# First full version of a DLRM recommendation tower: embedding lookup (indirect gathers plus one-hot matmuls), windowed feature interaction and three-layer MLP, in Bass with hand-placed semaphores over four 512-row chunks

A Trainium2 kernel in raw Bass, reviewed for correctness before it was run.

## The reference

~~~python
import numpy as np
import jax
import jax.numpy as jnp
def _softmax(x, axis=-1):
    return jax.nn.softmax(x, axis=axis)
def _gelu(x):
    return jax.nn.gelu(x, approximate=True)
def _silu(x):
    return jax.nn.silu(x)
def _sigmoid(x):
    return jax.nn.sigmoid(x)
def _layernorm(x, axis=-1, eps=1e-05):
    m = jnp.mean(x, axis=axis, keepdims=True)
    v = jnp.var(x, axis=axis, keepdims=True)
    return (x - m) / jnp.sqrt(v + eps)
def _scatter_add(tgt, idx, src, axis=0):
    return tgt.at[idx].add(src)
def _segment_sum(src, seg, n):
    return jax.ops.segment_sum(src, seg, n)
kernel_name = 'mk_dlrm_tower_d1_rec_r8_2d8ee4'
def setup_inputs(seed: int=0):
    np.random.seed(seed)
    _w = jnp.asarray
    def _rec_inputs():
        import jax
        import jax.numpy as jnp
        _tk = jax.random.key(seed)
        dense_ctx = jax.random.normal(jax.random.fold_in(_tk, 190), (2048, 16), jnp.float32)
        ids = jnp.stack([jax.random.randint(jax.random.fold_in(_tk, 200 + f), (2048,), 0, v, jnp.int32) for f, v in enumerate([12500, 1250, 1250, 125000, 1000, 1250, 12500, 1000, 12500, 125000, 1000, 12500, 1250, 1000, 125000, 1000])], axis=1)
        tbl_0 = 0.05 * jax.random.normal(jax.random.fold_in(_tk, 500 + 0), (12500, 16), jnp.float32)
        tbl_1 = 0.05 * jax.random.normal(jax.random.fold_in(_tk, 500 + 1), (1250, 16), jnp.float32)
        tbl_2 = 0.05 * jax.random.normal(jax.random.fold_in(_tk, 500 + 2), (1250, 16), jnp.float32)
        tbl_3 = 0.05 * jax.random.normal(jax.random.fold_in(_tk, 500 + 3), (125000, 16), jnp.float32)
        tbl_4 = 0.05 * jax.random.normal(jax.random.fold_in(_tk, 500 + 4), (1000, 16), jnp.float32)
        tbl_5 = 0.05 * jax.random.normal(jax.random.fold_in(_tk, 500 + 5), (1250, 16), jnp.float32)
        tbl_6 = 0.05 * jax.random.normal(jax.random.fold_in(_tk, 500 + 6), (12500, 16), jnp.float32)
        tbl_7 = 0.05 * jax.random.normal(jax.random.fold_in(_tk, 500 + 7), (1000, 16), jnp.float32)
        tbl_8 = 0.05 * jax.random.normal(jax.random.fold_in(_tk, 500 + 8), (12500, 16), jnp.float32)
        tbl_9 = 0.05 * jax.random.normal(jax.random.fold_in(_tk, 500 + 9), (125000, 16), jnp.float32)
        tbl_10 = 0.05 * jax.random.normal(jax.random.fold_in(_tk, 500 + 10), (1000, 16), jnp.float32)
        tbl_11 = 0.05 * jax.random.normal(jax.random.fold_in(_tk, 500 + 11), (12500, 16), jnp.float32)
        tbl_12 = 0.05 * jax.random.normal(jax.random.fold_in(_tk, 500 + 12), (1250, 16), jnp.float32)
        tbl_13 = 0.05 * jax.random.normal(jax.random.fold_in(_tk, 500 + 13), (1000, 16), jnp.float32)
        tbl_14 = 0.05 * jax.random.normal(jax.random.fold_in(_tk, 500 + 14), (125000, 16), jnp.float32)
        tbl_15 = 0.05 * jax.random.normal(jax.random.fold_in(_tk, 500 + 15), (1000, 16), jnp.float32)
        _rk = jax.random.fold_in(_tk, 7)
        r_x0 = -0.000233584 + 0.999828 * jax.random.normal(jax.random.fold_in(_rk, 101), (2048, 39, 16), jnp.float32)
        W_top1 = 0.0606339 * jax.random.normal(jax.random.fold_in(_tk, 801), (272, 512), jnp.float32)
        W_top2 = 0.0441942 * jax.random.normal(jax.random.fold_in(_tk, 802), (512, 256), jnp.float32)
        W_top3 = 0.0625 * jax.random.normal(jax.random.fold_in(_tk, 803), (256, 1), jnp.float32)
        b_top1 = jnp.zeros((512,), jnp.float32)
        b_top2 = jnp.zeros((256,), jnp.float32)
        return (dense_ctx, ids, tbl_0, tbl_1, tbl_2, tbl_3, tbl_4, tbl_5, tbl_6, tbl_7, tbl_8, tbl_9, tbl_10, tbl_11, tbl_12, tbl_13, tbl_14, tbl_15, r_x0, W_top1, b_top1, W_top2, b_top2, W_top3)
    dense_ctx, ids, tbl_0, tbl_1, tbl_2, tbl_3, tbl_4, tbl_5, tbl_6, tbl_7, tbl_8, tbl_9, tbl_10, tbl_11, tbl_12, tbl_13, tbl_14, tbl_15, r_x0, W_top1, b_top1, W_top2, b_top2, W_top3 = _rec_inputs()
    def _L0_rec_setup():
        import jax, jax.numpy as jnp
        import numpy as np
        B, S, F, D, K = (1024, 16, 39, 16, 16)
        key = jax.random.key(seed)
        k1, k2, k3, k4, k5 = jax.random.split(key, 5)
        xl = jax.random.normal(k1, (B, S, D), dtype=jnp.float32)
        x0 = jax.random.normal(k2, (B, F, D), dtype=jnp.float32)
        w = jnp.broadcast_to(jnp.eye(D, dtype=jnp.float32), (K, D, D)) + 0.02 * jax.random.normal(k3, (K, D, D), dtype=jnp.float32)
        alpha = jnp.ones((S * F, K), dtype=jnp.float32) + 0.02 * jax.random.normal(k4, (S * F, K), dtype=jnp.float32)
        hv = jnp.ones((K, D, 1), dtype=jnp.float32) + 0.02 * jax.random.normal(k5, (K, D, 1), dtype=jnp.float32)
        return {'xl': xl, 'x0': x0, 'w': w, 'alpha': alpha, 'hv': hv}
    _L0_rec_all = _L0_rec_setup()
    _L0_rec_in = {k: v for k, v in _L0_rec_all.items() if k in ('w', 'alpha', 'hv')}
    del _L0_rec_all
    return {'dense_ctx': dense_ctx, 'ids': ids, 'tbl_0': tbl_0, 'tbl_1': tbl_1, 'tbl_2': tbl_2, 'tbl_3': tbl_3, 'tbl_4': tbl_4, 'tbl_5': tbl_5, 'tbl_6': tbl_6, 'tbl_7': tbl_7, 'tbl_8': tbl_8, 'tbl_9': tbl_9, 'tbl_10': tbl_10, 'tbl_11': tbl_11, 'tbl_12': tbl_12, 'tbl_13': tbl_13, 'tbl_14': tbl_14, 'tbl_15': tbl_15, 'r_x0': r_x0, 'W_top1': W_top1, 'b_top1': b_top1, 'W_top2': W_top2, 'b_top2': b_top2, 'W_top3': W_top3, 'L0_rec_w': _L0_rec_in['w'], 'L0_rec_alpha': _L0_rec_in['alpha'], 'L0_rec_hv': _L0_rec_in['hv']}
def reference(dense_ctx, ids, tbl_0, tbl_1, tbl_2, tbl_3, tbl_4, tbl_5, tbl_6, tbl_7, tbl_8, tbl_9, tbl_10, tbl_11, tbl_12, tbl_13, tbl_14, tbl_15, r_x0, W_top1, b_top1, W_top2, b_top2, W_top3, L0_rec_w, L0_rec_alpha, L0_rec_hv):
    import jax
    import jax.numpy as jnp
    def _L0_rec_ref(xl, x0, w, alpha, hv):
        import jax, jax.numpy as jnp
        import numpy as np
        B, S, F, D, K = (1024, 16, 39, 16, 16)
        b, s, d = xl.shape
        f = x0.shape[1]
        A = jnp.repeat(x0, s, axis=1)
        Bm = jnp.repeat(xl, f, axis=2).reshape(b, s * f, d)
        out = jnp.einsum('bnh,bnd,nk,khd,kd->bkh', A, Bm, alpha, w, hv[..., 0])
        return out
    e = jnp.stack([tbl_0[ids[:, 0]], tbl_1[ids[:, 1]], tbl_2[ids[:, 2]], tbl_3[ids[:, 3]], tbl_4[ids[:, 4]], tbl_5[ids[:, 5]], tbl_6[ids[:, 6]], tbl_7[ids[:, 7]], tbl_8[ids[:, 8]], tbl_9[ids[:, 9]], tbl_10[ids[:, 10]], tbl_11[ids[:, 11]], tbl_12[ids[:, 12]], tbl_13[ids[:, 13]], tbl_14[ids[:, 14]], tbl_15[ids[:, 15]]], axis=1)
    z = _L0_rec_ref(e, r_x0, L0_rec_w, L0_rec_alpha, L0_rec_hv)
    z = z.reshape(z.shape[0], -1)
    h = jnp.concatenate([z, dense_ctx], axis=1)
    h = jnp.maximum(h @ W_top1 + b_top1, 0.0)
    h = jnp.maximum(h @ W_top2 + b_top2, 0.0)
    y = h @ W_top3
    return y
_drawn_inputs = setup_inputs
def setup_inputs(seed=0):
    import zlib
    import numpy as np
    out = dict(_drawn_inputs(seed))
    spreads = {'b_top1': (0.0, 0.1), 'b_top2': (0.0, 0.1)}
    factors = {}
    for name, (base, spread) in spreads.items():
        noise = np.random.default_rng([zlib.crc32(name.encode()), seed]).standard_normal(out[name].shape)
        drawn = base * np.exp(spread * noise) if base else spread * noise
        out[name] = jnp.asarray(drawn.astype(out[name].dtype))
    for name, factor in factors.items():
        out[name] = (out[name] * factor).astype(out[name].dtype)
    return out
~~~

## The kernel

A first version; none has passed the check yet.

The kernel computes the interaction `einsum` without building the repeated tensors. For each field it keeps an eight-wide window of the flattened embedding, folds `alpha`, `w` and `hv` into one weight `m_w`, and contracts it on the PE with the product of transposed `x0` and the windowed embedding.
Five small tables per later chunk (nine in the first) are looked up with one-hot bf16 matmuls against a three-way bf16 split of the table. The remaining fields are gathered by indirect DMA.
Each chunk's table lookups are spread over the 40 interaction units of the chunk before it, and the MLP tower follows on PE and ScalarE.

~~~python
from contextlib import ExitStack
import concourse.bass as bass
from concourse import mybir
B, F, S, D, K = 2048, 39, 16, 16, 16
P = 128
BT = 4
CH = BT * P
NCH = B // CH
FT = (F + 7) // 8
HP = D // 2
CW = 8
ZW = 2 * K
VOCAB = [12500, 1250, 1250, 125000, 1000, 1250, 12500, 1000, 12500, 125000, 1000, 12500, 1250, 1000, 125000, 1000]
TP = 125
SMALL = [4, 7, 10, 13, 15, 1, 2, 5, 12]
N_FIRST = len(SMALL)
N_LATER = 5
KT = [VOCAB[f] // TP for f in SMALL]
KT_AT = [sum(KT[:n]) for n in range(len(SMALL))]
KT_ALL = sum(KT)
H1, H2 = 512, 256
UNITS = BT * FT * 2
SPAN = 36 // (N_LATER + 1)
def window_start(f):
    base, inner = WINDOWS[f // 8]
    return base + 13 * (f % 8 // 2) + inner * (f % 2)
def _windows():
    found = []
    for ft in range(FT):
        fs = range(8 * ft, min(8 * ft + 8, F))
        found.append(next((base, inner) for base in range(S * D) for inner in range(4, 9)
                          if all(0 <= 256 * f // F - (base + 13 * (f % 8 // 2) + inner * (f % 2))
                                 and (256 * f + 255) // F - (base + 13 * (f % 8 // 2) + inner * (f % 2)) < CW
                                 for f in fs)))
    return found
WINDOWS = _windows()
EC = max(window_start(f) for f in range(8 * FT)) + CW
def program(nc, t):
    fp32, bf16, fp16, i32 = mybir.dt.float32, mybir.dt.bfloat16, mybir.dt.float16, mybir.dt.int32
    ALU, ACT, AX = mybir.AluOpType, mybir.ActivationFunctionType, mybir.AxisListType
    gathered_first = [f for f in range(S) if f not in SMALL[:N_FIRST]]
    gathered_later = [f for f in range(S) if f not in SMALL[:N_LATER]]
    ctx = ExitStack()
    with ctx:
        def sb(name, shape, dt):
            return ctx.enter_context(nc.sbuf_tensor(name, shape, dt))
        def sem(name):
            return ctx.enter_context(nc.semaphore(name))
        banks = [ctx.enter_context(nc.psum_tensor(f"bank{n}", [P, 512], fp32)) for n in range(8)]
        x_bank, z_bank, o_bank, w_bank = banks[0:2], banks[2:4], banks[4:6], banks[6:8]
        ident = sb("ident", [P, P], fp32)
        tower = sb("tower", [P, 10 * CH], fp32)
        h1 = tower[:, 0:4 * CH].rearrange("p (a c) -> p a c", a=H1 // P)
        h2 = tower[:, 4 * CH:6 * CH].rearrange("p (a c) -> p a c", a=H2 // P)
        z_t = tower[:, 6 * CH:8 * CH].rearrange("p (a c) -> p a c", a=2)
        z = tower[:, 8 * CH:10 * CH].rearrange("p (a c) -> p a c", a=BT)
        windows_c = tower[:].rearrange("p (g d c) -> p g d c", g=FT, d=D)
        h_mask = sb("h_mask", [P, 2 * P], fp32)
        k_mask = sb("k_mask", [P, K], fp32)
        row_no = sb("row_no", [P, KT_ALL], fp32)
        alpha = sb("alpha", [P, FT, K], fp32)
        w_dk = sb("w_dk", [P, 2, D], fp32)
        hv_dk = sb("hv_dk", [P, 2, 1], fp32)
        v_dk = sb("v_dk", [P, 2, D], fp32)
        v_diag = sb("v_diag", [P, 2, 2 * P], fp32)
        ab = sb("ab", [P // 2, FT, 2 * P], fp32)
        ab_t = sb("ab_t", [P, FT, 2, P], fp32)
        m_w = sb("m_w", [P, FT, 2 * P], fp32)
        table = sb("table", [TP, KT_ALL, D], fp32)
        rest1 = sb("rest1", [TP, KT_ALL, D], fp32)
        rest2 = sb("rest2", [TP, KT_ALL, D], fp32)
        parts = sb("parts", [TP, KT_ALL, 3, D], bf16)
        ids_all = sb("ids_all", [P, B // P, S], i32)
        ids_now = sb("ids_now", [P, BT, S], i32)
        ids_flat = sb("ids_flat", [P, S * B // P], i32)
        ids_half = sb("ids_half", [P, S * B // P], fp16)
        ids_b = sb("ids_b", [TP, N_LATER, B], fp16)
        ids_b0 = sb("ids_b0", [TP, N_FIRST - N_LATER, CH], fp16)
        onehot = sb("onehot", [TP, 2, max(KT), CH], bf16)
        e = sb("e", [P, BT, EC], fp32)
        e_cols = sb("e_cols", [P, BT, FT * P], fp32)
        e_win = sb("e_win", [P, FT, CH], fp32)
        x0 = sb("x0", [P, 2, CW, FT * P], fp32)
        prod = sb("prod", [P, 2, 512], fp32)
        ctx_t = sb("ctx_t", [D, B], fp32)
        w1_z = sb("w1_z", [P, 2, H1], fp32)
        w1_c = sb("w1_c", [D, H1], fp32)
        w2 = sb("w2", [P, H1 // P, H2], fp32)
        w3 = sb("w3", [P, H2 // P, 1], fp32)
        b1 = sb("b1", [P, H1 // P], fp32)
        b2 = sb("b2", [P, H2 // P], fp32)
        y = sb("y", [P, B // P], fp32)
        y_rows = sb("y_rows", [B // P, P], fp32)
        in_ids = sem("in_ids")
        in_ids_flat = sem("in_ids_flat")
        ids_stored = sem("ids_stored")
        in_ids_b = sem("in_ids_b")
        in_small = sem("in_small")
        in_win = sem("in_win")
        in_tables = sem("in_tables")
        in_tower = sem("in_tower")
        in_x0 = [sem(f"in_x0_{slot}") for slot in range(2)]
        gathered = sem("gathered")
        out_stored = sem("out_stored")
        ids_cast = sem("ids_cast")
        padded = sem("padded")
        v_made = sem("v_made")
        v_spread = sem("v_spread")
        ab_summed = sem("ab_summed")
        ab_kept = sem("ab_kept")
        ab_turned = sem("ab_turned")
        ab_t_kept = sem("ab_t_kept")
        m_summed = sem("m_summed")
        m_kept = sem("m_kept")
        split = sem("split")
        rest_made = sem("rest_made")
        ids_copied = sem("ids_copied")
        hot_made = sem("hot_made")
        hot_used = sem("hot_used")
        rows_kept = sem("rows_kept")
        e_spread = sem("e_spread")
        win_turned = sem("win_turned")
        win_kept = sem("win_kept")
        x_turned = sem("x_turned")
        prod_made = sem("prod_made")
        z_summed = sem("z_summed")
        z_kept = sem("z_kept")
        z_turned = sem("z_turned")
        z_t_kept = sem("z_t_kept")
        h1_summed = sem("h1_summed")
        h1_made = sem("h1_made")
        h2_summed = sem("h2_summed")
        h2_made = sem("h2_made")
        y_summed = sem("y_summed")
        w0_free = sem("w0_free")
        y_turned = sem("y_turned")
        y_kept = sem("y_kept")
        N_SMALL_LOADS = 7
        N_TOWER_LOADS = 7
        def tables_before(chunk):
            return chunk * N_LATER + (N_FIRST - N_LATER)
        def gathers_through(chunk):
            return chunk * (BT * len(gathered_later)) + BT * len(gathered_first)
        block = ctx.enter_context(nc.Block())
        @block.sync
        def _(sp):
            sp.dma_start(ids_flat[:], t["ids_t"].rearrange("f (a b) -> (f a) b", b=S * B // P)).then_inc(in_ids_flat, 16)
            sp.dma_start(ids_all[:], t["ids"].rearrange("(t p) f -> p t f", p=P)).then_inc(in_ids, 16)
            sp.dma_start(row_no[:], t["row_no"]).then_inc(in_small, 16)
            sp.dma_start(ident[:], t["ident"]).then_inc(in_small, 16)
            sp.dma_start(k_mask[:], t["k_mask"]).then_inc(in_small, 16)
            sp.dma_start(h_mask[:], t["h_mask"]).then_inc(in_small, 16)
            sp.dma_start(w_dk[:], t["w_dk"].rearrange("(a p) h -> p a h", p=P)).then_inc(in_small, 16)
            sp.dma_start(hv_dk[:, :, 0], t["hv_dk"]).then_inc(in_small, 16)
            sp.dma_start(alpha[:], t["alpha"].rearrange("(g p) k -> p g k", p=P)).then_inc(in_small, 16)
            sp.dma_start(windows_c, t["windows_c"]).then_inc(in_win, 16)
            sp.wait_ge(ids_stored, 16)
            for n in range(N_FIRST):
                row = t["ids_half"][SMALL[n]:SMALL[n] + 1, :]
                if n < N_LATER:
                    sp.dma_start(ids_b[:, n, :], row.to_broadcast([TP, B])).then_inc(in_ids_b, 16)
                else:
                    sp.dma_start(ids_b0[:, n - N_LATER, :], row[:, 0:CH].to_broadcast([TP, CH])).then_inc(in_ids_b, 16)
            def load_x0(rows, slot):
                sp.dma_start(x0[:, slot, :, :], t["x0"][rows, :].unsqueeze(1).to_broadcast([P, CW, FT * P])
                             ).then_inc(in_x0[slot], 16)
            for bt in range(2):
                load_x0(bass.ds(bt * P, P), bt)
            sp.dma_start(w1_z[:], t["w1_z"].rearrange("(a p) n -> p a n", p=P)).then_inc(in_tower, 16)
            sp.dma_start(w1_c[:], t["w1_c"]).then_inc(in_tower, 16)
            sp.dma_start(ctx_t[:], t["ctx_t"]).then_inc(in_tower, 16)
            sp.dma_start(b1[:], t["b1"]).then_inc(in_tower, 16)
            sp.dma_start(w2[:], t["w2"].rearrange("(a p) n -> p a n", p=P)).then_inc(in_tower, 16)
            sp.dma_start(b2[:], t["b2"]).then_inc(in_tower, 16)
            sp.dma_start(w3[:, :, 0], t["w3"]).then_inc(in_tower, 16)
            def reload_x0(i, bt):
                sp.wait_ge(x_turned, i * UNITS + (bt + 1) * (UNITS // BT))
                load_x0(bass.ds(i * CH + (bt + 2) * P, P), bt % 2)
            with sp.Fori(0, NCH - 1) as i:
                for bt in range(BT):
                    reload_x0(i, bt)
            for bt in range(BT - 2):
                reload_x0(NCH - 1, bt)
        @block.gpsimd
        def _(pool):
            def gathers(fields):
                for bt in range(BT):
                    for f in fields:
                        nc.gpsimd.indirect_dma_start(
                            out=e[:, bt, f * D:(f + 1) * D], out_offset=None, in_=t[f"tbl_{f}"][:, :],
                            in_offset=bass.IndirectOffsetOnAxis(ap=ids_now[:, bt, f:f + 1], axis=0)).then_inc(gathered, 16)
            pool.wait_ge(in_ids, 16)
            nc.gpsimd.tensor_copy(ids_now[:], ids_all[:, 0:BT, :]).then_inc(ids_copied, 1)
            pool.wait_ge(ids_copied, 1)
            gathers(gathered_first)
            with pool.Fori(1, NCH) as c:
                pool.wait_ge(e_spread, c)
                pool.wait_ge(in_ids, 16)
                nc.gpsimd.tensor_copy(ids_now[:], ids_all[:, bass.ds(c * BT, BT), :]).then_inc(ids_copied, 1)
                pool.wait_ge(in_ids, 16)
                pool.wait_ge(ids_copied, c + 1)
                gathers(gathered_later)
        @block.vector
        def _(dve):
            def make_hot(n, first_slot, slots, chunk):
                for k in range(first_slot, first_slot + slots):
                    if chunk is None:
                        ids = ids_b[:, n, 0:CH] if n < N_LATER else ids_b0[:, n - N_LATER, :]
                    else:
                        ids = ids_b[:, n, bass.ds(chunk * CH, CH)]
                    last = nc.vector.tensor_scalar(onehot[:, n % 2, k, :], ids, row_no[0:TP, KT_AT[n] + k:KT_AT[n] + k + 1],
                                                   None, ALU.is_equal)
                if first_slot + slots == KT[n]:
                    last.then_inc(hot_made, 1)
            def keep_rows(n):
                parts_ps = o_bank[n % 2][:, 0:BT * 3 * D].rearrange("p (b s d) -> p b d s", b=BT, s=3)
                f = SMALL[n]
                nc.vector.tensor_reduce(e[:, :, f * D:(f + 1) * D], parts_ps, AX.X, ALU.add).then_inc(rows_kept, 1)
            def keep_windows(chunk):
                for ft in range(FT):
                    dve.wait_ge(win_turned, chunk * FT + ft + 1)
                    nc.vector.tensor_copy(e_win[:, ft, :], o_bank[ft % 2][:]).then_inc(win_kept, 1)
            dve.wait_ge(in_ids_flat, 16)
            nc.vector.tensor_scalar(ids_half[:], ids_flat[:], 2048.0, None, ALU.min).then_inc(ids_cast, 1)
            nc.vector.memset(e[:, :, S * D:], 0.0).then_inc(padded, 1)
            dve.wait_ge(in_small, 16 * N_SMALL_LOADS)
            for a in range(2):
                last = nc.vector.tensor_scalar(v_dk[:, a, :], w_dk[:, a, :], hv_dk[:, a, :], None, ALU.mult)
            last.then_inc(v_made, 1)
            dve.wait_ge(v_made, 1)
            for a in range(2):
                last = nc.vector.tensor_tensor(
                    v_diag[:, a, :].rearrange("p (g k h) -> p g k h", g=HP, k=K),
                    v_dk[:, a, :].rearrange("p (g h) -> p g h", g=HP).unsqueeze(2).to_broadcast([P, HP, K, 2]),
                    k_mask[:].unsqueeze(1).unsqueeze(3).to_broadcast([P, HP, K, 2]), ALU.mult)
            last.then_inc(v_spread, 1)
            for ft in range(0, FT, 2):
                n = min(2, FT - ft)
                dve.wait_ge(ab_summed, ft // 2 + 1)
                src = (w_bank + z_bank)[ft // 2][0:P // 2, 0:n * 2 * P]
                nc.vector.tensor_copy(ab[:, ft:ft + n, :].rearrange("p a c -> p (a c)"), src).then_inc(ab_kept, 1)
            dve.wait_ge(split, 1)
            nc.vector.tensor_tensor(rest1[:], table[:], parts[:, :, 0, :], ALU.subtract).then_inc(rest_made, 1)
            dve.wait_ge(in_ids_b, 16 * N_FIRST)
            make_hot(0, 0, KT[0], None)
            dve.wait_ge(split, 2)
            nc.vector.tensor_tensor(rest2[:], rest1[:], parts[:, :, 1, :], ALU.subtract).then_inc(rest_made, 1)
            make_hot(1, 0, KT[1], None)
            for ft in range(0, FT, 2):
                n = min(2, FT - ft)
                dve.wait_ge(m_summed, ft // 2 + 1)
                src = (w_bank + z_bank)[ft // 2][:, 0:n * 2 * P].rearrange("p (a c) -> p a c", a=n)
                last = nc.vector.tensor_tensor(m_w[:, ft:ft + n, :], src,
                                               h_mask[:].unsqueeze(1).to_broadcast([P, n, 2 * P]), ALU.mult)
                last.then_inc(m_kept, 1)
            nc.vector.memset(y[:, 0:1], 0.0).then_inc(w0_free, 1)
            for n in range(N_FIRST):
                dve.wait_ge(hot_used, n + 1)
                keep_rows(n)
                if n + 2 < N_FIRST:
                    make_hot(n + 2, 0, KT[n + 2], None)
            keep_windows(0)
            def chunk_units(i, more):
                for u in range(UNITS):
                    bt, ft = u // (2 * FT), u % (2 * FT) // 2
                    dve.wait_ge(x_turned, i * UNITS + u + 1)
                    if u >= 2:
                        dve.wait_ge(z_summed, i * UNITS + u - 1)
                    elif u == 0:
                        dve.wait_ge(win_kept, (i + 1) * FT)
                    nc.vector.tensor_tensor(
                        prod[:, u % 2, :].rearrange("p (q b) -> p q b", q=4),
                        x_bank[u % 2][:].rearrange("p (q b) -> p q b", q=4),
                        e_win[:, ft, bt * P:(bt + 1) * P].unsqueeze(1).to_broadcast([P, 4, P]),
                        ALU.mult).then_inc(prod_made, 1)
                    if not more:
                        continue
                    base = tables_before(i + 1)
                    n, at = u // SPAN, u % SPAN
                    if n < N_LATER:
                        if at == 0:
                            dve.wait_ge(hot_used, base + max(n - 1, 0))
                        lo, hi = KT[n] * at // SPAN, KT[n] * (at + 1) // SPAN
                        if hi > lo:
                            make_hot(n, lo, hi - lo, i + 1)
                    n, at = u // SPAN - 2, u % SPAN
                    if 0 <= n < N_LATER and at == 1:
                        dve.wait_ge(hot_used, base + n + 1)
                        keep_rows(n)
                if more:
                    dve.wait_ge(prod_made, (i + 1) * UNITS)
                    keep_windows(i + 1)
            with dve.Fori(0, NCH - 1) as i:
                chunk_units(i, True)
            chunk_units(NCH - 1, False)
        @block.scalar
        def _(act):
            for n in range(N_FIRST):
                act.dma_start(table[:, KT_AT[n]:KT_AT[n] + KT[n], :],
                              t[f"tbl_{SMALL[n]}"].rearrange("(p k) d -> p k d", p=TP)).then_inc(in_tables, 16)
            act.wait_ge(ids_cast, 1)
            act.dma_start(t["ids_half"].rearrange("f (a b) -> (f a) b", b=S * B // P), ids_half[:]).then_inc(ids_stored, 16)
            act.wait_ge(in_tables, 16 * N_FIRST)
            nc.scalar.copy(parts[:, :, 0, :], table[:]).then_inc(split, 1)
            act.wait_ge(rest_made, 1)
            nc.scalar.copy(parts[:, :, 1, :], rest1[:]).then_inc(split, 1)
            for ft in range(0, FT, 2):
                n = min(2, FT - ft)
                act.wait_ge(ab_turned, ft // 2 + 1)
                src = (x_bank + z_bank[1:])[ft // 2][:, 0:n * P].unsqueeze(2).to_broadcast([P, n * P, 2])
                nc.scalar.copy(ab_t[:, ft:ft + n, :, :].rearrange("p a s (c h) -> p (a s c) h", h=2), src).then_inc(ab_t_kept, 1)
            act.wait_ge(rest_made, 2)
            nc.scalar.copy(parts[:, :, 2, :], rest2[:]).then_inc(split, 1)
            def spread_e(chunk, tables, chunk_is_first):
                act.wait_ge(rows_kept, tables)
                act.wait_ge(gathered, gathers_through(chunk) * 16)
                if not chunk_is_first:
                    act.wait_ge(win_turned, chunk * FT)
                else:
                    act.wait_ge(padded, 1)
                for ft in range(FT):
                    base, inner = WINDOWS[ft]
                    for fi in range(4):
                        f_lo, h = divmod(fi, 2)
                        src = bass.AP(e, base + inner * f_lo, [[BT * EC, P], [EC, BT], [1, CW], [13, 4]])
                        dst = bass.AP(e_cols, ft * P + 2 * f_lo + h, [[BT * FT * P, P], [FT * P, BT], [16, CW], [4, 4]])
                        last = nc.scalar.copy(dst, src)
                last.then_inc(e_spread, 1)
            spread_e(0, N_FIRST, True)
            act.wait_ge(in_tower, 16 * N_TOWER_LOADS)
            def chunk_tower(i, more):
                for half in range(2):
                    if half == 1 and more:
                        spread_e(i + 1, tables_before(i + 2), False)
                    act.wait_ge(z_summed, i * UNITS + (half + 1) * (UNITS // 2))
                    nc.scalar.copy(z[:, 2 * half:2 * half + 2, :].rearrange("p a c -> p (a c)"),
                                   z_bank[half][:]).then_inc(z_kept, 1)
                act.wait_ge(z_turned, i + 1)
                for a in range(2):
                    nc.scalar.copy(z_t[:, a, :], w_bank[a][:]).then_inc(z_t_kept, 1)
                for m in range(H1 // P):
                    act.wait_ge(h1_summed, i * (H1 // P) + m + 1)
                    nc.scalar.activation(h1[:, m, :], w_bank[m % 2][:], ACT.Relu, bias=b1[:, m:m + 1]).then_inc(h1_made, 1)
                for n in range(H2 // P):
                    act.wait_ge(h2_summed, i * (H2 // P) + n + 1)
                    nc.scalar.activation(h2[:, n, :], w_bank[n % 2][:], ACT.Relu, bias=b2[:, n:n + 1]).then_inc(h2_made, 1)
                act.wait_ge(y_summed, i + 1)
                nc.scalar.copy(y[:, bass.ds(i * BT, BT)], w_bank[0][:, 0:BT]).then_inc(w0_free, 1)
            with act.Fori(0, NCH - 1) as i:
                chunk_tower(i, True)
            chunk_tower(NCH - 1, False)
            act.wait_ge(y_turned, 1)
            nc.scalar.copy(y_rows[:], w_bank[1][0:B // P, 0:P]).then_inc(y_kept, 1)
            act.wait_ge(y_kept, 1)
            act.dma_start(t["out"].rearrange("(t p) o -> t (p o)", p=P), y_rows[:]).then_inc(out_stored, 16)
            act.wait_ge(out_stored, 16)
        @block.tensor
        def _(pe):
            def table_rows(n, k0, k1):
                for k in range(k0, k1):
                    bt, slot = divmod(k, KT[n])
                    last = nc.tensor.matmul(o_bank[n % 2][:, bt * 3 * D:(bt + 1) * 3 * D],
                                            onehot[:, n % 2, slot, bt * P:(bt + 1) * P],
                                            parts[:, KT_AT[n] + slot, :, :].rearrange("p s d -> p (s d)"),
                                            start=slot == 0, stop=slot == KT[n] - 1)
                if k1 == BT * KT[n]:
                    last.then_inc(hot_used, 1)
            def turn_windows(ft):
                for bt in range(BT):
                    last = nc.tensor.transpose(o_bank[ft % 2][:, bt * P:(bt + 1) * P],
                                               e_cols[:, bt, ft * P:(ft + 1) * P], ident[:])
                last.then_inc(win_turned, 1)
            def turn_x(u):
                bt, ft, half = u // (2 * FT), u % (2 * FT) // 2, u % 2
                row = CW * FT * P
                for q in range(4):
                    at = (bt % 2) * row + ft * HP + 4 * half + q
                    src = bass.AP(x0, at, [[2 * row, P], [FT * HP, P]])
                    last = nc.tensor.transpose(x_bank[u % 2][:, q * P:(q + 1) * P], src, ident[:])
                last.then_inc(x_turned, 1)
            def contract(u):
                bt, ft, half = u // (2 * FT), u % (2 * FT) // 2, u % 2
                for q in range(4):
                    hp = 4 * half + q
                    at = (bt % 2) * 2 * P + hp * ZW
                    last = nc.tensor.matmul(z_bank[bt // 2][:, at:at + ZW], prod[:, u % 2, q * P:(q + 1) * P],
                                            m_w[:, ft, hp * ZW:(hp + 1) * ZW],
                                            start=ft == 0 and hp == 0, stop=ft == FT - 1, skip_group_check=True)
                last.then_inc(z_summed, 1)
            def turn_z(half):
                for bt in (2 * half, 2 * half + 1):
                    for a in range(2):
                        last = nc.tensor.transpose(w_bank[a][:, bt * P:(bt + 1) * P], z[:, bt, a * P:(a + 1) * P], ident[:])
                return last
            pe.wait_ge(in_small, 16 * N_SMALL_LOADS)
            pe.wait_ge(in_win, 16)
            ab_bank = w_bank + z_bank
            for ft in range(FT):
                for d in range(D):
                    at = (ft % 2) * 2 * P + d * K
                    last = nc.tensor.matmul(ab_bank[ft // 2][0:P // 2, at:at + K], windows_c[:, ft, d, :], alpha[:, ft, :], start=True, stop=True)
                if ft % 2 or ft == FT - 1:
                    last.then_inc(ab_summed, 1)
            turned_bank = x_bank + z_bank[1:]
            for ft in range(FT):
                if ft % 2 == 0:
                    pe.wait_ge(ab_kept, ft // 2 + 1)
                for a in range(2):
                    at = (ft % 2 * 2 + a) * (P // 2)
                    last = nc.tensor.transpose(turned_bank[ft // 2][:, at:at + P // 2], ab[:, ft, a * P:(a + 1) * P],
                                               ident[0:P // 2, 0:P // 2])
                if ft % 2 or ft == FT - 1:
                    last.then_inc(ab_turned, 1)
            pe.wait_ge(v_spread, 1)
            for ft in range(FT):
                if ft % 2 == 0:
                    pe.wait_ge(ab_t_kept, ft // 2 + 1)
                at = ft % 2 * 2 * P
                for a in range(2):
                    last = nc.tensor.matmul(ab_bank[ft // 2][:, at:at + 2 * P], ab_t[:, ft, a, :], v_diag[:, a, :],
                                            start=a == 0, stop=a == 1)
                if ft % 2 or ft == FT - 1:
                    last.then_inc(m_summed, 1)
            pe.wait_ge(in_x0[0], 16)
            for u in range(2):
                turn_x(u)
            pe.wait_ge(split, 3)
            for n in range(N_FIRST):
                pe.wait_ge(hot_made, n + 1)
                if n >= 2:
                    pe.wait_ge(rows_kept, n - 1)
                table_rows(n, 0, BT * KT[n])
            pe.wait_ge(e_spread, 1)
            for ft in range(FT):
                if ft >= 2:
                    pe.wait_ge(win_kept, ft - 1)
                turn_windows(ft)
            pe.wait_ge(m_kept, (FT + 1) // 2)
            pe.wait_ge(in_tower, 16 * N_TOWER_LOADS)
            def chunk_all(i, more):
                for u in range(UNITS):
                    pe.wait_ge(prod_made, i * UNITS + u + 1)
                    contract(u)
                    if u + 2 < UNITS:
                        if (u + 2) % (UNITS // BT) == 0:
                            bt = (u + 2) // (UNITS // BT)
                            pe.wait_ge(in_x0[bt % 2], i * 32 + 16 * (bt // 2 + 1))
                        turn_x(u + 2)
                    if more:
                        base = tables_before(i + 1)
                        n, at = u // SPAN - 1, u % SPAN
                        if 0 <= n < N_LATER:
                            if at == 0:
                                pe.wait_ge(hot_made, base + n + 1)
                                if n == 0:
                                    pe.wait_ge(win_kept, (i + 1) * FT)
                                if n >= 2:
                                    pe.wait_ge(rows_kept, base + n - 1)
                            table_rows(n, BT * KT[n] * at // SPAN, BT * KT[n] * (at + 1) // SPAN)
                    if u == UNITS // 2 + 2:
                        pe.wait_ge(z_kept, i * 2 + 1)
                        pe.wait_ge(w0_free, i + 1)
                        turn_z(0)
                if more:
                    pe.wait_ge(in_x0[0], i * 32 + 48)
                    for u in range(2):
                        turn_x(u)
                pe.wait_ge(z_kept, i * 2 + 2)
                turn_z(1).then_inc(z_turned, 1)
                if more:
                    pe.wait_ge(e_spread, i + 2)
                    turn_windows(0)
                    turn_windows(1)
                def window_step(ft):
                    if more:
                        pe.wait_ge(win_kept, (i + 1) * FT + ft - 1)
                        turn_windows(ft)
                pe.wait_ge(z_t_kept, i * 2 + 2)
                for m in range(H1 // P):
                    if m >= 2:
                        pe.wait_ge(h1_made, i * (H1 // P) + m - 1)
                    for a in range(2):
                        nc.tensor.matmul(w_bank[m % 2][:], w1_z[:, a, m * P:(m + 1) * P], z_t[:, a, :],
                                         start=a == 0, stop=False)
                    nc.tensor.matmul(w_bank[m % 2][:], w1_c[:, m * P:(m + 1) * P], ctx_t[:, bass.ds(i * CH, CH)],
                                     start=False, stop=True).then_inc(h1_summed, 1)
                    if m == 1:
                        window_step(2)
                window_step(3)
                for n in range(H2 // P):
                    for m in range(H1 // P):
                        if n == 0 and m >= 2:
                            pe.wait_ge(h1_made, i * (H1 // P) + m + 1)
                        if n == 0 and m == 0:
                            pe.wait_ge(h1_made, i * (H1 // P) + 3)
                        last = nc.tensor.matmul(w_bank[n % 2][:], w2[:, m, n * P:(n + 1) * P], h1[:, m, :],
                                                start=m == 0, stop=m == H1 // P - 1)
                    last.then_inc(h2_summed, 1)
                window_step(4)
                pe.wait_ge(h2_made, (i + 1) * (H2 // P))
                for bt in range(BT):
                    for n in range(H2 // P):
                        last = nc.tensor.matmul(w_bank[0][:, bt:bt + 1], h2[:, n, bt * P:(bt + 1) * P], w3[:, n, :],
                                                start=n == 0, stop=n == H2 // P - 1)
                last.then_inc(y_summed, 1)
            with pe.Fori(0, NCH - 1) as i:
                chunk_all(i, True)
            chunk_all(NCH - 1, False)
            pe.wait_ge(w0_free, NCH + 1)
            nc.tensor.transpose(w_bank[1][0:B // P, 0:P], y[:], ident[:]).then_inc(y_turned, 1)
def _constants():
    import numpy as np
    part = np.arange(P)
    windows_c = np.zeros((P, FT, D, CW, 8), np.float32)
    for f in range(F):
        for g in range(256):
            j, d = divmod(g, D)
            windows_c[(f % 8) * 16 + j, f // 8, d, (256 * f + g) // F - window_start(f), f % 8] = 1.0
    h_mask = (part[:, None] % 2 == np.arange(2 * P)[None, :] % 2).astype(np.float32)
    k_mask = (part[:, None] % K == np.arange(K)[None, :]).astype(np.float32)
    row_no = np.concatenate([part[:, None] * kt + np.arange(kt)[None, :] for kt in KT], axis=1).astype(np.float32)
    return {"windows_c": windows_c.reshape(P, FT, D, 64), "h_mask": h_mask, "k_mask": k_mask,
            "row_no": row_no, "ident": np.eye(P, dtype=np.float32)}
def kernel(**inputs):
    import numpy as np
    import concourse.bacc as bacc
    from concourse.bass_utils import run_bass_kernel_spmd
    a = {name: np.asarray(value) for name, value in inputs.items()}
    w1 = a["W_top1"]
    x0 = np.concatenate([a["r_x0"], np.zeros((B, 8 * FT - F, D), np.float32)], axis=1)
    x0 = x0.reshape(B, FT, 8, HP, 2).transpose(0, 2, 4, 1, 3)
    arrays = _constants()
    arrays.update({f"tbl_{f}": a[f"tbl_{f}"] for f in range(S)})
    arrays.update({
        "ids": a["ids"], "ids_t": a["ids"].T, "x0": x0.reshape(B, FT * P), "ctx_t": a["dense_ctx"].T,
        "alpha": np.concatenate([a["L0_rec_alpha"], np.zeros((8 * 16 * FT - S * F, K), np.float32)]),
        "w_dk": a["L0_rec_w"].transpose(2, 0, 1).reshape(D * K, D),
        "hv_dk": a["L0_rec_hv"].transpose(1, 0, 2).reshape(2, P).T,
        "w1_z": w1[0:K * D].reshape(K, HP, 2, H1).transpose(1, 0, 2, 3).reshape(K * D, H1), "w1_c": w1[K * D:],
        "b1": a["b_top1"].reshape(H1 // P, P).T, "w2": a["W_top2"], "b2": a["b_top2"].reshape(H2 // P, P).T,
        "w3": a["W_top3"].reshape(H2 // P, P).T,
    })
    arrays = {f"{name}_dram": np.ascontiguousarray(value) for name, value in arrays.items()}
    nc = bacc.Bacc("TRN2", target_bir_lowering=False, num_devices=1)
    t = {name.removesuffix("_dram"): nc.dram_tensor(name, value.shape, mybir.dt.from_np(value.dtype), kind="ExternalInput").ap()
         for name, value in arrays.items()}
    t["ids_half"] = nc.dram_tensor("ids_half_dram", (S, B), mybir.dt.float16).ap()
    t["out"] = nc.dram_tensor("out_dram", (B, 1), mybir.dt.float32, kind="ExternalOutput").ap()
    program(nc, t)
    return run_bass_kernel_spmd(nc, [arrays], core_ids=[0]).results[0]["out_dram"]
~~~

## The check

The check is the build for the chip, then a run in the instruction-level simulator with its race detector on. The run must end, and the outputs must be finite and agree with the reference within bounds. The ways it can end:

A. it passes
B. a data race: two accesses to the same memory (SBUF, PSUM or DRAM) that nothing orders, a PSUM bank conflict among them
C. a semaphore race: a wait that different increments can meet, or an increment or clear that is not ordered with a wait and can change what the wait sees
D. deadlock or hang: instructions wait on each other for ever, whether the build finds the cycle, the simulator stops, or the run times out
E. NaN or inf turns up in an output or on the way
F. wrong values: finite, but they differ from the reference by more than the check allows
G. a read of memory that was never written or still holds another tile's data, or an access out of bounds
H. the build refuses the kernel: no space, an operand or instruction that the hardware rules do not allow, or a check of the builder such as low-precision accumulation
I. the chip stops the program with an error

## The review, before the run

**Layouts.** With n = 16f + j, the repeated operand is `e_flat[(256f+16j+d)//39]`, which is what `windows_c` encodes. Solving `_windows` by hand gives bases 0, 52, 104, 157, 209 with inner 6, 7, 7, 7, 7. So `next` always finds a pair, and `EC` = 255 + 8 = 263. Columns 256..262 are zeroed and ordered by `padded`.
- The interaction partition is c·16 + f8·2 + h in `ab_t`, in the `e_cols` destination and in the stride-40 read of `x0`. The last read is 39 + 40·127 = 5119, inside one slot.
- `z` columns are (g,k,h), and `w1_z` is permuted to match.
- Padded field 39 meets zero `x0`, zero `alpha` and finite `e`.

**Numerics.** Ids of the small tables stay below 1250, so they are exact in fp16. Three bf16 parts carry an fp32 row, and `tensor_reduce` sums them in fp32. The rest is fp32.

**Space.** SBUF adds up to about 200,088 bytes per partition. The Trainium skill's SBUF page gives about 208 KiB usable, so it fits. PSUM uses exactly eight banks.

**z accumulation.** `start=ft == 0 and hp == 0` opens each `bt` once, and the other seven column groups start without it. By the Trainium skill's PSUM page, a starting matmul clears the written-bits of the whole bank and leaves the data, so those groups overwrite first and then add. When `bt` 1 starts in the same bank, `bt` 0 is already complete.

**PSUM reuse.**
- `x_bank`: `turn_x(u + 2)` follows the wait on `prod_made` for u.
- `z_bank`: the copies are waited at u = 22 (`i * 2 + 1`) and before `turn_z(1)` (`i * 2 + 2`).
- `o_bank`: table n waits for `rows_kept` of n−2. Table 0 waits `win_kept >= (i + 1) * FT`. Windows follow `e_spread`, which follows all `rows_kept`.
- `w_bank`: `w0_free` is 1 from VectorE plus 1 per chunk. The waits are i+1 and finally 5, and 5 arrive. ScalarE's first increment can only follow chunk 0's wait.
- Setup banks are released by `ab_kept`, `ab_t_kept` and `m_kept >= 3`.

**SBUF reuse.**
- `prod`: `z_summed >= i*40+u-1` covers u ≥ 2. Units 0 and 1 of a later chunk have no such wait. They are covered because `keep_windows` waited for `win_turned`, which PE raises after `contract(39)`.
- `e_win`: the read waits `win_kept`; the overwrite waits `prod_made`.
- `e`: gathers wait `e_spread >= c`. `keep_rows` for the next chunk is behind `win_turned`, hence behind the previous spread.
- `e_cols`: the spread waits `win_turned >= chunk * FT`.
- `onehot`: the `hot_used` thresholds are base + max(n−1, 0), which is right for two slots.
- `ids_now`: overwritten only after `gathered`, through `e_spread`.
- `tower` is shared with `windows_c`; the ScalarE writes come after PE results that follow those reads.
- `v_dk` to `v_diag` on one engine has its `v_made` wait, and `rest1` to `rest2` is ordered through `split`.

**DMA counts.** 7 small, 7 tower, 9 tables and 9 id rows match their waits. Each `in_x0` slot gets two loads per chunk, and the thresholds i·32+16, +32 and +48 match. A slot's next load is issued only after its previous one was waited on. `gathered` steps are 28 then 44 per chunk, and each wait asks for the whole sum issued so far.

**Progress.** The later-table schedule for n is: hot rows at u = 6n..6n+5, PE at 6n+6..6n+11, and `keep_rows` at 6n+13. The last is u = 37, so `spread_e(i + 1)` can finish before ScalarE copies half 1. PE at u = 22 needs only half 0, copied before the spread. In setup, the chain `split` 1, `rest_made` 1, `split` 2, `ab_t_kept`, `m_summed` has no cycle.

**Least trusted place.** The least direct ordering is units 0 and 1 overwriting `prod` at a chunk boundary, with order only through PE program order and `win_turned`. It holds on paper. Builder acceptance of the hand-made `bass.AP` operands and register-valued waits is the other open risk, though their partition steps equal full rows.

A 0.66, B 0.08, C 0.03, D 0.04, E 0.01, F 0.05, G 0.03, H 0.09, I 0.01

Forecast: A.

## The result

The version passed the check.

## Why

The run shown is one pass, with the race detector on. There is no earlier try and no run with a part left out, so the reasons below come from reading the code. Each "slip" is not run.

**`prod` across chunks.** Units 0 and 1 skip the `z_summed` wait. VectorE first runs `keep_windows(i + 1)`, which waits on `win_turned`. PE raises that semaphore in `turn_windows`, which comes after `contract(39)` in its stream, and matmuls complete in program order. So slots 0 and 1 have been read. The wait `dve.wait_ge(x_turned, i * UNITS + u + 1)` beside the write orders it too, because PE runs `turn_x` for units 0 and 1 of the next chunk after `contract(39)`. Slip: moving both that `turn_x` and `turn_windows` ahead of the last two `contract` calls would leave the overwrite unordered.

**Spread inside the tower.** ScalarE copies half 0 of `z` before `spread_e(i + 1, tables_before(i + 2), False)`. In PE's unit loop the wait `pe.wait_ge(z_kept, i * 2 + 1)` at u = 22 stands before `turn_x` of units 25 and up. The last `keep_rows` is at u = 37. Slip: spreading before half 0 would make ScalarE wait for `rows_kept`, VectorE for `x_turned`, and PE for `z_kept`, which is a cycle.

**z accumulation.** `start=ft == 0 and hp == 0` clears the bank's written-bits once per `bt`; the other column groups overwrite first and then add. Slip: `start=ft == 0` would clear the bits again at each `hp`. The groups already written would then overwrite their `ft` 0 sum at `ft` 1, and values would be wrong.

**Padding of `e`.** Field 39's window starts at 255, so it reads columns 255 to 262. `nc.vector.memset(e[:, :, S * D:], 0.0)` fills 256 to 262, ordered by `padded`. Slip: without it `spread_e` would read memory that was never written.

**`w_bank` in the tower.** The transposes of `z` fill both banks; then seven uses (four of h1, two of h2, the last layer) alternate on them:
- `turn_z(0)` waits for `w0_free`, i + 1.
- h1 waits for `z_t_kept`, and from m = 2 for `h1_made` of m − 2.
- h2 at n = 0 waits for `i * (H1 // P) + 3`, which frees bank 0; the m = 3 wait of +4 also frees bank 1 before n = 1.
- The last layer waits for both `h2_made` increments.

Slip: +2 in place of +3 would let h2 start over bank 0 while h1's third block is still being copied.

**Lookup.** `onehot` has two slots, and `base + max(n - 1, 0)` asks, from n = 2 on, for the use of table n − 2, and for n = 0 and 1 for all tables of the chunks before. Ids are clamped at 2048 before the fp16 cast. All compared ids lie below 1250, so equality is exact.

**One semaphore, two raisers.** `w0_free` gets one increment from VectorE and one per chunk from ScalarE. ScalarE's first follows `y_summed`, which PE raises after its own wait for 1. So the two raisers cannot stand in for each other.

The evidence does not settle which waits could be removed, how close the outputs come to the bounds, or how fast the kernel is.

## On a chip

Nothing shown ran on a chip, so timing, PSUM collisions and fp32 results there remain open. By the code, each reuse of a PSUM bank has a wait or PE program order before it, and each accumulation group is opened by a `start` in its bank, so it does not depend on bits left by an earlier kernel, which the Trainium skill's PSUM page says persist.

## The review in hindsight

The forecast was right. It rests on following waits through the streams of the other engines. "They are covered because `keep_windows` waited for `win_turned`, which PE raises after `contract(39)`" is a right reason for that reuse, but "order only through PE program order and `win_turned`" overlooks the `x_turned` wait written next to the access, which orders it as well. "PE at u = 22 needs only half 0, copied before the spread" closed the most likely cycle. The window bases, the count of 263 columns and the 28 and 44 gathers also hold when recounted.

There are also gaps. The `w_bank` bullet covers only `w0_free`; the hand-over between the transposes, h1, h2 and the last layer goes through `z_t_kept`, `h1_made` and `h2_made`, and the review does not count those. The DRAM round trip of `ids_half`, ordered by `ids_stored`, is not traced either. Both turn out to be ordered. The 0.08 on a data race could have been smaller had those lines been worked through.

## What to carry to other kernels

When a double-buffered slot skips its own wait on the first trips of a chunk, look, first among the waits beside the access, for a later instruction of the reading engine that the writer has already waited on, and check that the reading engine completes its instructions in program order, as the PE does with matmuls. When work for the next chunk is threaded through the current one, write down the unit at which each engine raises and waits, and check that no engine stops before the unit that would release it. When several column groups share a PSUM bank and its 32-partition quadrants, check that no matmul there carries `start` after the first one while the groups are open.
